# A change to a kernel

A Trainium2 kernel in raw Bass. Each change is traced through the code before it is run; then its result is given, and at the end why.

## The inputs

From the reference program:

~~~python
kernel_name = 'mk_hybrid_d1_jaxref_r8_379b2b'
~~~

The reference program's inputs, by name, type and shape:

~~~text
L0_attn_a_x: float32 [4, 512, 128]
L0_attn_a_Wq: float32 [128, 128]
L0_attn_a_Wk: float32 [128, 128]
L0_attn_a_Wv: float32 [128, 128]
L0_attn_a_Wo: float32 [128, 128]
L0_attn_a_bo: float32 [128]
L0_attn_b_A: float32 [256, 16]
L0_attn_b_Bm: float32 [256, 16]
L0_attn_b_Cm: float32 [16, 256]
L0_attn_b_Dv: float32 [256]
L0_attn_b_W_dt: float32 [256, 1]
L0_attn_b_conv_w: float32 [256, 1, 3]
L0_attn_b_W_in: float32 [512, 128]
L0_attn_b_W_out: float32 [128, 256]
L0_ffn_Wg: float32 [8, 128]
L0_ffn_bg: float32 [8]
L0_ffn_bias: float32 [8]
L0_ffn_W1: float32 [8, 512, 128]
L0_ffn_b1: float32 [8, 512]
L0_ffn_W2: float32 [8, 128, 512]
L0_ffn_b2: float32 [8, 128]
L0_ffn_Ws1: float32 [512, 128]
L0_ffn_bs1: float32 [512]
L0_ffn_Ws2: float32 [128, 512]
L0_ffn_bs2: float32 [128]
~~~

## The kernel

This version passes the check below. Parts that the changes do not touch are left out, as marked.

~~~python
from contextlib import ExitStack
import numpy as np
import concourse.bass as bass
from concourse import mybir
ALU = mybir.AluOpType
ACT = mybir.ActivationFunctionType
AX = mybir.AxisListType
F32 = mybir.dt.float32
F16 = mybir.dt.float16
I32 = mybir.dt.int32
BF16 = mybir.dt.bfloat16
P = 128
D = 128
B = 4
L = 512
TT = L // P
# ... lines 17 to 31 left out
HP = H // 2
PAIRS = B * HP
QUADS = PAIRS // 2
MAX_UNITS = ((0, 1), (2,), (3,))
PROB_UNITS = ((0,), (1,), (2, 3))
PROB_AT = (0, L, 2 * L - P)
PROBS = sum(L - P * j for j in range(TT))
STATS_IN = {0: 2, 7: 3}
TOPS_TO = [0, 0, 0, 1, 2, 4, 5, 6, 8, 9, 10, 12, 13, 14] + [16] * (PAIRS - 13)
# ... lines 41 to 43 left out
VW = 16
VS = 2 * VW + HD + 1
HALVES = ((0, 3), (1, 2))
Q = 4
# ... lines 48 to 61 left out
SLOTS_IN = {4: (1, 0, 6), 5: (1, 6, 12), **{8 * b - 6 + i: (b, 3 * i, 3 * i + 3) for b in (2, 3) for i in range(4)}}
FILL_ROWS = 4
FILLS_FROM = 2
EARLY_FILLS = 2 * (PAIRS - FILLS_FROM) - len(SLOTS_IN)
FFN_LINKS = 7
SCAN_LINKS = 9
X_SCALE = 2.0 ** 12
TOP = 2.0 ** 14
EXPONENT = 0x7F800000
TINY = 2.0 ** -60
RING = 3
def ring_order():
    order = [("xn", 0), ("q", 0), ("k", 0), ("v", 0)]
    order += [("S", 0, u) for u in range(3)]
    order += [("xn", 1), ("S", 1, 0), ("q", 1), ("S", 1, 1), ("S", 1, 2), ("k", 1)]
    for n in range(PAIRS):
        a, p = divmod(n, HP)
        ahead = n + 2 < PAIRS
        if ahead:
            order += [("S", n + 2, 0), ("S", n + 2, 1)]
        order += [("T", n, 0)]
# ... lines 83 to 90 stand in the diff
            order += [("wo", a - 1)]
# ... lines 92 to 98 stand in the diff
ROW = 2 * D + 4
SPARE = (E + 8) * P + 2
RESULTS = SPARE + 2 * B * L
TILES_OF = B * L // P
XG, GT, HT, YT, AT_GO = 7, 3, 3, 8, 16
LAG = 3
WT = 8
WROW = 2 * F
GROUPS = (0, 4, 13, 26, NT)
EXPERTS = (0, 13, 26, NT)
IN_RANGE = "a tile's expert is a count of at most E, its rows lie below E + 1 lists"
BIAS_ROWS = 3 * E * C
S_AT = TILES_OF
ROW_AT = S_AT + NT
BASE_AT = ROW_AT + NT
ONES_AT = BASE_AT + E
MOD_AT = ONES_AT + E
PART_AT = MOD_AT + C
TOK_AT = PART_AT + 3
FILL_AT = TOK_AT + B * TT
FILLS = E + ROWS // P - E * B * L // P
GRIDS = FILL_AT + ROW // 2 + 2 * (FILLS - 1)
NEAR = 2
# ... lines 122 to 131 left out
NORMS = 8
BANKS = 8
def bank_order():
    order = []
# ... lines 136 to 146 left out
        return [("gr", 0, b), ("rt", 0, b)]
    order += [("gx", 0, 0), ("gx", 0, 1), ("gg", 0, 0), ("gx", 0, 2), ("gg", 0, 1), ("gg", 0, 2)] + of_choice(0)
    order += of_shared(0, 0) + of_choice(1) + [("gx", 0, 3), ("gg", 0, 3)] + of_choice(2) + of_shared(0, 1) + of_choice(3)
    for b in range(B):
        order += [("sd", 0, b)]
        if b + 2 < B:
            order += of_shared(0, b + 2)
        order += [("ba", 0, b)]
    order += [("wa",), ("sw",)]
    order += of_tiles(0)
    def of_scan(name, b):
        return [(name, b, c) for c in range(2)]
    def half_shared(b, half):
        return of_shared(1, b)[2 * half:2 * half + 2]
    order += [("sx", 0), ("dt", 0)] + of_scan("xc", 0) + of_scan("y", 0) + [("sx", 1)] + of_scan("xc", 1) + [("dt", 1), ("sx", 2)]
    order += [("mo", 0)] + of_scan("y", 1) + [("sx", 3), ("gx", 1, 0), ("dt", 2), ("gg", 1, 0)] + of_scan("y", 2)
    order += half_shared(0, 0) + [("mo", 1), ("gr", 1, 0)] + half_shared(0, 1) + [("rt", 1, 0)] + of_scan("xc", 2)
    order += [("gx", 1, 1), ("sd", 1, 0), ("dt", 3), ("gg", 1, 1)] + half_shared(1, 0) + [("mo", 2)] + of_scan("y", 3)
    order += [("gr", 1, 1)] + half_shared(1, 1) + [("ba", 1, 0)] + of_scan("xc", 3) + [("gx", 1, 2), ("rt", 1, 1), ("sd", 1, 1)]
    order += [("gg", 1, 2)] + half_shared(2, 0) + [("mo", 3), ("gr", 1, 2)] + half_shared(2, 1) + [("ba", 1, 1), ("gx", 1, 3)]
    order += [("rt", 1, 2), ("gg", 1, 3)] + half_shared(3, 0) + [("sd", 1, 2), ("gr", 1, 3)] + half_shared(3, 1)
# ... lines 168 to 174 stand in the diff
    if unit[0] == "xc" or unit[0] == "su" and unit[1] == 1:
        return "wide"
    if unit[0] in ("sx", "dt", "mo") or unit[0] in ("gx", "gg", "gr", "rt", "sd", "ba") and unit[1] == 1:
        return "rest"
    return "all"
def homes():
    homes, in_ring, in_bank = {}, {ring: 0 for ring in RINGS}, [0] * BANKS
    for unit in bank_order():
        ring = ring_of(unit)
        bank = RINGS[ring][in_ring[ring] % len(RINGS[ring])]
        in_ring[ring] += 1
        in_bank[bank] += 1
        homes[unit] = (bank, in_bank[bank])
    return homes
HOMES = homes()
def bank_of(unit):
    return HOMES[unit][0]
def count_of(unit):
    return HOMES[unit][1]
def hybrid_block_kernel(nc, x_in, wqkv_in, wo_in, bo_in, w1_in, b1_in, w2_in, b2_in, wg_in, gate_rows_in,
                        a_in, bm_in, cm_in, dv_in, wdt_in, conv_in, win_in, win_rows_in, wout_in, b1e_in, grids_in,
                        counts_in,
                        cos_in, sin_in, fold_in, ident_dram, neg_eye_in, mask_qk_in, mask_kq_in, out):
    with ExitStack() as ctx:
        def sb(name, shape, dt=F32):
            return ctx.enter_context(nc.sbuf_tensor(name, shape, dt))
        def sem(name):
            return ctx.enter_context(nc.semaphore(name))
        ps = ctx.enter_context(nc.psum_tensor("ps", [P, 8, 512], F32))
        wqkv = sb("wqkv", [P, 5 * D])
        wo = sb("wo", [P, D])
# ... lines 206 to 252 left out
        max_words = sb("max_words", [P, 2, 2, TT])
        max_rows = sb("max_rows", [4 * TT, 2, P], BF16)
        v_flat = sb("v_tok", [P, 2 * TT * HP * VS + VW])
        v_tok = v_flat[:, 0:2 * TT * HP * VS].rearrange("p (a t g w) -> p a t g w", a=2, t=TT, g=HP)
        fold = sb("fold", [P, Q * VW])
# ... lines 258 to 261 left out
        weighed = sb("weighed", [P, L])
        rec = sb("rec", [P, TT, Q])
# ... lines 264 to 297 left out
        def part(t, at, shape, dt=F32):
# ... lines 299 to 301 left out
            flat = t[:, at:at + size]
            return (flat if dt == F32 else flat.bitcast(dt)).rearrange(f"p ({names}) -> p {names}", **sizes)
        tile_row, weight_row, tile_expert = (weighed[:, NT * i:NT * (i + 1)].bitcast(I32) for i in range(4, 7))
        which = part(weighed, 7 * NT, [NT, C], BF16)
        expert_of, tiles_past, first_row, list_end = (weighed[:, NT * i:NT * (i + 1)] for i in range(4))
# ... lines 307 to 353 left out
        slot_full = [sem(f"slot_full{s}") for s in range(RING)]
        slot_free = [sem(f"slot_free{s}") for s in range(RING)]
# ... lines 356 to 368 left out
        bounds_ready = sem("bounds_ready")
        scales_ready = sem("scales_ready")
        high_ready = sem("high_ready")
        low_ready = sem("low_ready")
        var_ready = sem("var_ready")
        rstd_ready = sem("rstd_ready")
        xna_ready = sem("xna_ready")
        ident16_ready = sem("ident16_ready")
        warm_ready = sem("warm_ready")
        wqkv_in_place = sem("wqkv_in_place")
        q_parts = sem("q_parts")
        first_k_parts = sem("first_k_parts")
        first_step = sem("first_step")
        parts_ready = sem("parts_ready")
        heads_set = sem("heads_set")
        tables_in = sem("tables_in")
        placed = sem("placed")
        split_done = sem("split_done")
        max_turned = sem("max_turned")
        max_copied = sem("max_copied")
        max_placed = [sem(f"max_placed{i}") for i in range(2)]
# ... lines 390 to 395 stand in the diff
        late_in = sem("late_in")
        goes_to_ready = sem("goes_to_ready")
        scale_rows_ready = sem("scale_rows_ready")
        zeroed = sem("zeroed")
        weights_stored = sem("weights_stored")
        wt_loaded = [sem(f"wt_loaded{i}") for i in range(WT)]
        post_step = sem("post_step")
        xf_ready = sem("xf_ready")
        rows_ready = sem("rows_ready")
        last_high_ready = sem("last_high_ready")
        last_rows_ready = sem("last_rows_ready")
        x16_ready = sem("x16_ready")
        sel_ready = sem("sel_ready")
        route_ready = sem("route_ready")
        idx_ready = sem("idx_ready")
        scattered = [sem(f"scattered{b}") for b in range(B)]
        map_ready = sem("map_ready")
        bias_ready = sem("bias_ready")
        own_high_ready = sem("own_high_ready")
        own_low_ready = sem("own_low_ready")
        xg_loaded = [sem(f"xg_loaded{i}") for i in range(XG)]
# ... lines 417 to 439 left out
        attn_loads = [(fold, fold_in), (neg_eye, neg_eye_in), (mask_qk, mask_qk_in),
                      (mask_kq, mask_kq_in), (wo, wo_in), (bo, bo_in)]
# ... lines 442 to 455 left out
        def hid16_of(b):
            return hid16_odd if b % 2 else hid16_even
        def routeT_of(r, b):
            return routeT4[:, b] if r == 0 else routeT
        def xrow_of(r, b):
            return xrow4[:, b] if r == 0 else xrow[:, b % 2]
        def xrow_words_of(r, b):
            return xrow4_words[:, b] if r == 0 else xrow_words[:, b % 2]
        block = ctx.enter_context(nc.Block())
        def whole(t):
            return t[:] if not isinstance(t, bass.AP) else t
        def whole_row(t):
            return t.rearrange("p e f -> p (e f)" if len(t.shape) == 3 else "p e c d -> p (e c d)")
        def piece_of(t, piece):
            return whole_row(t)[:, piece * PIECE:(piece + 1) * PIECE]
        PV_BANK = 6
        Q2_BANK = 7
        def slot_of(unit):
            return TURN[unit] % RING
        def bank(unit, k=0):
# ... lines 476 to 483 stand in the diff
            sp.dma_start(ident[:], ident_dram).then_inc(ident_in, 16)
            sp.dma_start(wqkv[:], wqkv_in).then_inc(wqkv_in_place, 16)
            sp.dma_start(cos, cos_in).then_inc(tables_in, 16)
            sp.dma_start(sin, sin_in).then_inc(tables_in, 16)
            sp.dma_start(x_all[:, 1], x_dram[1]).then_inc(x_loaded[1], 16)
            for dst, src in attn_loads:
                sp.dma_start(whole(dst), src).then_inc(consts_in, 16)
            def place(b, part, k, slot):
                sp.dma_start((q1T, kT)[k][slot::HD, b % 2], parts[:, part, k, :]).then_inc(placed, 16)
            sp.wait_ge(heads_set, 2)
            for k in range(2):
                sp.wait_ge((q_parts, first_k_parts)[k], 1)
                for slot in (Q_SLOTS, K_SLOTS)[k][0]:
                    place(0, 0, k, slot)
            for part in range(1, PARTS):
                sp.wait_ge(q_parts, part + 1)
                for slot in Q_SLOTS[part]:
                    place(0, part, 0, slot)
            for b in (2, 3):
                sp.dma_start(x_all[:, b], x_dram[b]).then_inc(x_loaded[b], 16)
            for dst, src in scan_loads:
                sp.dma_start(whole(dst), src).then_inc(scan_in, 16)
            def place_max(n):
                a, p = divmod(n, HP)
                sp.wait_ge(max_copied, n + 1)
                for w in range(2):
                    sp.dma_start(q1T[MAX_AT + w::W2, a % 2, p, :].rearrange("h (t k) -> h t k", t=TT),
                                 max_rows[w::2, n % 2, :]).then_inc(max_placed[n % 2], 16)
# ... lines 512 to 515 left out
            def place_some(b, start, end):
                sp.wait_ge(heads_set, 4)
                for part, k, slot in PLACINGS[start:end]:
# ... lines 519 to 522 left out
            for n in range(PAIRS):
# ... lines 524 to 542 left out
            def tiles(r):
# ... lines 544 to 547 left out
                def weights_from(s):
                    end = min([g for g in GROUPS if g > s])
                    weights_at.extend(numbers(weight_row[0:1, s:end], E * P))
                def rows_from(s):
                    end = min([g for g in GROUPS if g > s])
                    rows_at.extend(numbers(tile_row[0:1, s:end], ROWS - P))
# ... lines 554 to 600 left out
        def _(pool):
# ... lines 602 to 611 left out
            nc.gpsimd.memset(v_tok[:, :, :, :, 2 * VW + HD:2 * VW + HD + 1], 1.0).then_inc(pads_set, 1)
# ... lines 613 to 628 left out
            def rope(a):
                for name in ("q", "k"):
                    pool.wait_ge(slot_free[slot_of((name, a))], filled((name, a)))
                plain, swapped = (qk_rows[:, :, i, :] for i in range(2))
                x, rest = (t.rearrange("p t d -> p (t d)").rearrange("p (k l) -> p k l", k=2) for t in (rope_c[:], rope_s[:]))
# ... lines 634 to 636 left out
                link(nc.gpsimd.tensor_tensor(rest, swapped, sin.unsqueeze(1).broadcast_to([P, 2, L]), ALU.mult))
                link(nc.gpsimd.tensor_tensor(x, x, rest, ALU.add))
# ... lines 639 to 641 left out
                link(nc.gpsimd.tensor_tensor(rest, x, high, ALU.subtract))
                nc.gpsimd.tensor_copy(middle, rest).then_inc(parts_ready, 1)
                pool.wait_ge(parts_ready, done + 2)
                nc.gpsimd.tensor_tensor(low, rest, middle, ALU.subtract).then_inc(parts_ready, 1)
# ... lines 646 to 678 left out
            def combine(b):
                for t in range(TT):
                    pool.wait_ge(gathered[b * TT + t], 16)
                at = 2 * (b - NEAR)
                far_link(nc.gpsimd.tensor_tensor(yg[:, b], yg[:, b], wts[:, 0, b].unsqueeze(3).broadcast_to([P, TT, 2, D]), ALU.mult), at + 1)
                far_link(nc.gpsimd.tensor_tensor(yg[:, b, :, 0, :], yg[:, b, :, 0, :], yg[:, b, :, 1, :], ALU.add), at + 2)
# ... lines 685 to 688 left out
            def bias_table():
# ... lines 690 to 692 left out
                scaled, rest = (bias_tmp[rows, i * P:(i + 1) * P] for i in range(2))
# ... lines 694 to 696 left out
                link(nc.gpsimd.tensor_tensor(rest, scaled, high, ALU.subtract))
                link(nc.gpsimd.tensor_copy(low, rest))
                link(nc.gpsimd.tensor_tensor(rest, rest, low, ALU.subtract))
                link(nc.gpsimd.tensor_scalar(rest, rest, grids[rows, PART_AT + 2:PART_AT + 3], None, ALU.mult))
                link(nc.gpsimd.tensor_scalar(scaled, low, grids[rows, PART_AT + 1:PART_AT + 2], None, ALU.mult))
                link(nc.gpsimd.tensor_tensor(rest, rest, scaled, ALU.add))
                link(nc.gpsimd.tensor_scalar(scaled, high, grids[rows, PART_AT:PART_AT + 1], None, ALU.mult))
                nc.gpsimd.tensor_tensor(bias_rows[rows, :], rest, scaled, ALU.add).then_inc(bias_ready, 1)
            def split_rows(r, b):
                g = r * B + b
                pool.wait_ge(xf_ready, TT * (g + 1))
                if r == 0:
                    pool.wait_ge(pv_made, PAIRS - 1)
# ... lines 710 to 775 left out
        def _(act):
            def take(unit):
                act.wait_ge(slot_full[slot_of(unit)], filled(unit))
                return bank(unit)
            def cast(of, part):
                nc.scalar.copy(parts[:, part, of, :], (rope_c, rope_s)[part][:].rearrange("p t d -> p (t d)")[:, of * L:(of + 1) * L]
# ... lines 782 to 791 left out
                        nc.scalar.dma_start(kT[slot::HD, 0], parts[:, part, 1, :]).then_inc(placed, 16)
            def exps(n, u):
                of = take(("T", n, u))
                if u == 0 and n >= 2:
                    act.wait_ge(pv_made, n - 1)
                size = sum(L - P * j for j in PROB_UNITS[u])
                nc.scalar.activation(probs[:, n % 2, :, PROB_AT[u]:PROB_AT[u] + size], ps[:, of:of + 2, 0:size],
                                     ACT.Exp).then_inc(slot_free[slot_of(("T", n, u))], 1)
            def take_weighed(g):
                act.wait_ge(pv_made, 2 * g + 2)
                nc.scalar.copy(weighed[:], ps[:, PV_BANK, :]).then_inc(weighed_ready, 1)
            def pre_tokens(a):
                of = take(("xn", a))
                nc.scalar.copy(xnT[:], ps[:, of, :]).then_inc(slot_free[slot_of(("xn", a))], 1)
            def far_apply(a):
                act.wait_ge(slot_full[slot_of(("xn", a - 1))], filled(("xn", a - 1)))
                act.wait_ge(far_shift, a)
                for t in range(TT):
                    nc.scalar.activation(xn[:, t, :], x_all[:, a, t, :], ACT.Identity, bias=shift[:, a, t:t + 1],
                                         scale=rstd[:, a, t:t + 1]).then_inc(xna_ready, 1)
            def copy_max(n):
# ... lines 813 to 819 stand in the diff
                    act.wait_ge(parts_ready, PARTS * (a - 1))
                nc.scalar.activation(qk_rows[:, 0].rearrange("p s l -> p (s l)"), ps[:, of:of + 2, :].rearrange("p a l -> p (a l)"),
                                     ACT.Identity, scale=1.0 / HD).then_inc(slot_free[slot_of(("q", a))], 1)
            def pre_keys(a):
                of = take(("k", a))
                if a >= 2:
                    act.wait_ge(parts_ready, PARTS * (a - 1))
                nc.scalar.copy(qk_rows[:, 1].rearrange("p s l -> p (s l)"),
                               ps[:, of:of + 2, :].rearrange("p a l -> p (a l)")).then_inc(slot_free[slot_of(("k", a))], 1)
            def pre_values(a):
                of = take(("v", a))
                for q in range(2):
                    ins = nc.scalar.copy(v_tok[:, a % 2, :, :, 2 * VW * q:2 * VW * q + HD].rearrange("p t (g h) d -> p (t g) h d", h=2),
                                         ps[:, of, :].rearrange("p (g q h d) -> p q g h d", q=2, h=2, d=HD)[:, q])
                ins.then_inc(slot_free[slot_of(("v", a))], 1)
            def post_tokens(a):
                of = take(("at", a))
                nc.scalar.copy(attT[:], ps[:, of, :]).then_inc(slot_free[slot_of(("at", a))], 1)
            def take_high_weights(k, piece):
                raw, parts, scale = ((w1_raw, w1, up_scale), (w2_raw, w2, down_scale))[k]
                if k == 0 and piece == 0:
                    act.wait_ge(scales_ready, 1)
                raw, high = piece_of(raw, piece), piece_of(parts[:, 0], piece)
                nc.scalar.activation(high, raw, ACT.Identity, scale=scale[:]).then_inc(high_ready, 1)
            act.wait_ge(warm_ready, 1)
            nc.scalar.activation(attT[:, 0:1], weighed[:, 0:1], ACT.Exp)
            pre_tokens(0)
            first_parts()
            act.wait_ge(pads_set, 3)
            pre_values(0)
            far_apply(1)
            for dst, src in ffn_loads:
                nc.scalar.dma_start(whole(dst), src).then_inc(ffn_in, 16)
            pre_tokens(1)
            copy_max(0)
            pre_queries(1)
            pre_keys(1)
            for n in range(PAIRS):
# ... lines 858 to 866 stand in the diff
                    post_tokens(a - 1)
                if n in XN_IN:
                    pre_tokens(XN_IN[n])
                if n in Q_IN:
                    pre_queries(Q_IN[n])
                if n in K_IN:
                    pre_keys(K_IN[n])
                if n in V_IN:
                    pre_values(V_IN[n])
                if n in APPLY_IN:
                    far_apply(APPLY_IN[n])
                if n >= HIGH_FROM:
                    for piece in range(PIECES_TO[n - HIGH_FROM], PIECES_TO[n - HIGH_FROM + 1]):
                        take_high_weights(piece // PIECES, piece % PIECES)
            def take2(unit):
                act.wait_ge(bank_full[bank_of(unit)], count_of(unit))
                return bank_of(unit)
            def scan_constants():
                of = take2(("wa",))
                nc.scalar.copy(wa[:], ps[0:N, of, 0:1]).then_inc(bank_free[of], 1)
                of = take2(("sw",))
                nc.scalar.copy(step_w[:], ps[:, of, 0:STEP_AT + N]).then_inc(bank_free[of], 1)
            def tokens_T(b):
# ... lines 890 to 892 left out
                nc.scalar.copy(xnT2[:, b % 2, :], ps[:, of, :]).then_inc(bank_free[of], 1)
            def tokens_T_high(b):
                of = take2(("gx", 1, b))
                act.wait_ge(x16_ready, B + b - 1)
                nc.scalar.copy(xnT2[:, b % 2, :], ps[:, of, :]).then_inc(xnT_ready, 1)
# ... lines 898 to 900 left out
                nc.scalar.copy(x16T[:, b % 2, 0, :], ps[:, of, :]).then_inc(bank_free[of], 1)
# ... lines 902 to 914 left out
            def last_rows_high():
                act.wait_ge(xf_ready, TT * 2 * B)
                act.wait_ge(scattered[B - 3], 16 * 2 * TT * 2)
                nc.scalar.copy(xrow_of(1, B - 1)[:, :, 0:D], xf_of(1, B - 1)).then_inc(last_high_ready, 1)
# ... lines 919 to 951 left out
            def route_T(r, b):
# ... lines 953 to 957 left out
                nc.scalar.copy(routeT_of(r, b), ps[0:X, of, :]).then_inc(bank_free[of], 1)
# ... lines 959 to 977 left out
            def scan_first(b):
                of = take2(("sx", b))
                nc.scalar.copy(xsT[:, b, :], ps[:, of, :]).then_inc(bank_free[of], 1)
            def scan_step(b):
# ... lines 982 to 984 left out
                nc.scalar.copy(step, ps[STEP_AT:STEP_AT + N, of, :]).then_inc(step_ready, 1)
# ... lines 986 to 1001 left out
            take_weighed(QUADS - 1)
# ... lines 1003 to 1079 left out
        def _(pe):
            def give(unit):
                if filled(unit) > 1:
                    pe.wait_ge(slot_free[slot_of(unit)], filled(unit) - 1)
                return bank(unit)
            def read_by(unit):
                pe.wait_ge(slot_free[slot_of(unit)], filled(unit))
            def pre_tokens(a):
                to = give(("xn", a))
# ... lines 1089 to 1091 left out
                mm.then_inc(slot_full[slot_of(("xn", a))], 1)
            def pre_rows(a, name):
                to = give((name, a))
                read_by(("xn", a))
                at = 2 * D * ("q", "k").index(name)
                for i in range(2):
                    mm = pe.matmul(ps[:, to + i, :], wqkv[:, at + i * D:at + (i + 1) * D], xnT[:], start=True, stop=True)
                mm.then_inc(slot_full[slot_of((name, a))], 1)
            def pre_values(a):
                to = give(("v", a))
# ... lines 1102 to 1104 left out
                mm.then_inc(slot_full[slot_of(("v", a))], 1)
            def scores(n, u):
                a, p = divmod(n, HP)
                to = give(("S", n, u))
                if u == 0 and p == 0:
                    pe.wait_ge(placed, 16 * len(PLACINGS) * (a + 1))
                o = 0
                for t in MAX_UNITS[u]:
                    keys = P * (t + 1)
                    for h in range(2):
                        rows = slice(W2 * h, W2 * h + MAX_AT)
                        pe.matmul(ps[:, to + h, o:o + keys], q1T[rows, a % 2, p, t * P:(t + 1) * P],
                                  kT[rows, a % 2, p, 0:keys], start=True, stop=False)
                    for r in range(2):
                        for h in range(2):
                            rows = slice(W2 * h, W2 * h + W2)
                            mm = pe.matmul(ps[:, to + h, o + keys - P:o + keys], neg_eye[rows, r, :], mask_qk[rows, r, :],
                                           start=False, stop=(r == 1))
                    o += keys
                mm.then_inc(slot_full[slot_of(("S", n, u))], 1)
            def turn_max(n):
# ... lines 1126 to 1132 stand in the diff
                to = give(("T", n, u))
                if n == 0 and u == 0:
                    zero_products(ps[:, to, :], 8)
                if u == 0:
                    pe.wait_ge(max_placed[n % 2], 32 * (n // 2 + 1))
                o = 0
                for j in PROB_UNITS[u]:
                    size = L - P * j
                    for h in range(2):
                        rows = slice(W2 * h, W2 * h + MAX_AT + 2)
                        pe.matmul(ps[:, to + h, o:o + size], kT[rows, a % 2, p, j * P:(j + 1) * P],
                                  q1T[rows, a % 2, p, j * P:L], start=True, stop=False)
                    for r in range(2):
                        for h in range(2):
                            rows = slice(W2 * h, W2 * h + W2)
                            mm = pe.matmul(ps[:, to + h, o:o + P], neg_eye[rows, r, :], mask_kq[rows, r, :],
                                           start=False, stop=(r == 1))
                    o += size
                mm.then_inc(slot_full[slot_of(("T", n, u))], 1)
            def weigh_values(n):
                a, p = divmod(n, HP)
                if p == 0:
                    read_by(("v", a))
                if n == 0:
                    pe.wait_ge(pv_cleared, 1)
                if n >= 2 and n % 2 == 0:
                    pe.wait_ge(weighed_ready, n // 2)
                read_by(("T", n, 2))
                at = {j: PROB_AT[u] + sum(L - P * i for i in PROB_UNITS[u] if i < j) for u in range(3) for j in PROB_UNITS[u]}
                for j in range(TT):
                    half = 0 if j in HALVES[0] else 1
                    for h in range(2):
                        group = OW * (2 * half + h)
                        at_v = (((a % 2) * TT + j) * HP + p // 2 * 2 + h) * VS + VW * (p % 2)
                        mm = pe.matmul(ps[group:group + OW, PV_BANK, j * P:L],
                                       v_flat[:, at_v:at_v + OW],
                                       probs[:, n % 2, h, at[j]:at[j] + L - P * j],
# ... lines 1170 to 1183 stand in the diff
            def project(a):
                to = give(("wo", a))
                read_by(("at", a))
                for t in range(TT):
                    mm = pe.matmul(ps[:, to, t * D:(t + 1) * D], attT[:, t * P:(t + 1) * P], wo[:], start=True, stop=True)
                mm.then_inc(slot_full[slot_of(("wo", a))], 1)
            def zero_products(to, products):
                zeros = weighed[:].bitcast(BF16)
                for _ in range(products):
                    pe.matmul(to, zeros[:, 0:P], zeros[:, 0:L], start=True, stop=True, skip_group_check=True)
            def warm_up(products):
                zero_products(ps[:, Q2_BANK, :], products)
            pe.wait_ge(warm_ready, 1)
            warm_up(4)
            pe.wait_ge(x_loaded[0], 16)
            warm_up(3)
            pe.wait_ge(ident_in, 16)
            pe.wait_ge(var_ready, 1)
            warm_up(3)
            pre_tokens(0)
            warm_up(5)
# ... lines 1205 to 1217 left out
            for u in range(3):
                scores(0, u)
            pre_tokens(1)
            scores(1, 0)
            turn_max(0)
            pre_rows(1, "q")
            scores(1, 1)
            scores(1, 2)
            pre_rows(1, "k")
            for n in range(PAIRS):
                a, p = divmod(n, HP)
                ahead = n + 2 < PAIRS
                if ahead:
                    scores(n + 2, 0)
                    scores(n + 2, 1)
                if n + 1 < PAIRS:
                    turn_max(n + 1)
                if n >= 1:
                    weigh_values(n - 1)
                scores_T(n, 0)
# ... lines 1238 to 1246 stand in the diff
                    project(a - 1)
                if n in XN_IN:
                    pre_tokens(XN_IN[n])
                if n in Q_IN:
                    pre_rows(Q_IN[n], "q")
                if n in K_IN:
                    pre_rows(K_IN[n], "k")
                if n in V_IN:
                    pre_values(V_IN[n])
            weigh_values(PAIRS - 1)
            pe.wait_ge(scan_in, 16 * len(scan_loads))
            pe.wait_ge(ffn_in, 16 * len(ffn_loads))
            pe.wait_ge(low_ready, 2 * PIECES)
            given = [0]
            def give2(unit):
                assert AT[unit] == given[0], unit
                given[0] += 1
                if count_of(unit) > 1:
                    pe.wait_ge(bank_free[bank_of(unit)], count_of(unit) - 1)
                return bank_of(unit)
# ... lines 1267 to 1270 left out
            def stay_awake(to, products):
                for _ in range(products):
                    pe.matmul(ps[:, to, :], ident_f16[:], w1[:, 0, 0, :], start=True, stop=True, skip_group_check=True)
# ... lines 1274 to 1292 left out
            def gates(r, b):
# ... lines 1294 to 1300 left out
                pe.matmul(ps[:, to, 0:TT * E], ones[:], gate_rows[:].rearrange("r t e -> r (t e)"), start=True,
                          stop=False, skip_group_check=True)
                for t in range(TT):
                    mm = pe.matmul(ps[:, to, t * E:(t + 1) * E], xnT2[:, b % 2, t * P:(t + 1) * P], wg[:], start=False,
                                   stop=True, skip_group_check=True)
                full(("gg", r, b), mm)
            def ranks(r, b):
# ... lines 1308 to 1311 left out
                pe.matmul(ps[:, to, 0:TT * E], counts[:, 0, :], flat, start=True, stop=False, skip_group_check=True)
                for k in range(TT):
                    mm = pe.matmul(ps[:, to, (k + 1) * E:(TT + 1) * E], counts[:, 1, :], flat[:, 0:(TT - k) * E],
                                   start=False, stop=(k == TT - 1), skip_group_check=True)
# ... lines 1316 to 1343 left out
            def own_outputs(r, b):
                to = give2(("ba", r, b))
                read2(("rt", r, b))
                for t in range(TT):
                    pe.matmul(ps[:, to, t * D:(t + 1) * D], routeT_of(r, b)[:, t * P:(t + 1) * P], b2[:], start=(t == 0), stop=False,
                              skip_group_check=True)
                read2(("sd", r, b))
                for t in range(TT):
                    mm = pe.matmul(ps[:, to, t * D:(t + 1) * D], ownT[:, t * P:(t + 1) * P], ident[:], start=False, stop=True,
                                   skip_group_check=True)
                full(("ba", r, b), mm)
            def experts_of(s, end):
                return list(nc.values_load_multi_w_load_instructions(tile_expert[0:1, s:end], engines=[mybir.EngineType.PE], min_val=0, max_val=E,
                                                                     skip_runtime_bounds_check_because=IN_RANGE)[1])
            def tiles(r, expert):
# ... lines 1359 to 1378 left out
                def up(s):
                    n = r * NT + s
                    to = give2(("up", r, s))
                    pe.matmul(ps[:, to, :], bias_rows[0:BIAS_ROWS, :], which[0:BIAS_ROWS, s, :].unsqueeze(2).broadcast_to([BIAS_ROWS, C, P]),
                              start=True, stop=False, skip_group_check=True)
                    pe.wait_ge(wt_loaded[s % WT], 16 * (r * len(range(s % WT, NT, WT)) + s // WT + 1))
                    read2(("tr", r, s))
                    for c in range(C):
                        for w, v in PRODUCTS:
                            mm = pe.matmul(ps[:, to, c * P:(c + 1) * P], w1t[:, s % WT, w, c * P:(c + 1) * P], xgT[:, n % GT, v, :], start=False, stop=(v == 1), skip_group_check=True)
# ... lines 1389 to 1391 left out
                def down(s):
# ... lines 1393 to 1398 left out
                    for c in range(C):
                        parts = w2[:, :, bass.ds(expert[s], 1), c, :].rearrange("p w o d -> p w (o d)")
                        pe.matmul(halves, hid16_t[:, n % HT, 0, c * P:(c + 1) * P], parts, start=(c == 0), stop=False, skip_group_check=True)
                        mm = pe.matmul(halves[:, 0, :], hid16_t[:, n % HT, 1, c * P:(c + 1) * P], parts[:, 0, :], start=False,
                                       stop=(c == C - 1), skip_group_check=True)
# ... lines 1404 to 1445 left out
            def scan_direct(b):
                pe.wait_ge(win_dv_ready, 1)
                for c in range(2):
                    to = give2(("y", b, c))
                    read2(("sx", b))
                    pe.matmul(ps[:, to, :], win_dv[:, c * P:(c + 1) * P], xsT[:, b, :], start=True, stop=False, skip_group_check=True)
            def scan_outputs(b):
                pe.wait_ge(state_ready, b + 1)
                for c in range(2):
                    mm = pe.matmul(ps[:, bank_of(("y", b, c)), :], cm[:, c * P:(c + 1) * P], state[:, b % 2, :], start=False, stop=True,
                                   skip_group_check=True)
                    full(("y", b, c), mm)
            def scan_project_back(b):
                to = give2(("mo", b))
                stay_awake(to, 3)
                for c in (1, 0):
                    read2(("y", b, c))
                    for t in range(TT):
                        mm = pe.matmul(ps[:, to, t * D:(t + 1) * D], z_of(b)[:, c, t * P:(t + 1) * P], wout[:, c, :],
                                       start=(c == 1 and t == 0), stop=(c == 0), skip_group_check=True)
                full(("mo", b), mm)
            def choice(b):
                ranks(0, b)
                route_T(0, b)
            pe.wait_ge(max_copied, PAIRS)
            for u in range(3):
                read_by(("T", PAIRS - 1, u))
            tokens_T(0, 0)
            weighed_T(QUADS - 1)
            tokens_T(0, 1)
            gates(0, 0)
            post_tokens(B - 1)
            tokens_T(0, 2)
# ... lines 1479 to 1485 stand in the diff
            read_by(("wo", B - 1))
            route_T(0, 0)
            shared_up(0, 0)
            choice(1)
            tokens_T(0, 3)
            gates(0, 3)
            choice(2)
            shared_up(0, 1)
            choice(3)
            first_experts = []
            for b in range(B):
                shared_down(0, b)
                if b + 2 < B:
                    shared_up(0, b + 2)
                if b >= B - 2:
                    pe.wait_ge(map_ready, 1)
                    first_experts.extend(experts_of(EXPERTS[b - 2], EXPERTS[b - 1]))
                own_outputs(0, b)
            scan_constants()
            tiles(0, first_experts)
# ... lines 1506 to 1564 left out
        def _(dve):
# ... lines 1566 to 1575 left out
            def take(unit):
                dve.wait_ge(slot_full[slot_of(unit)], filled(unit))
                return bank(unit)
            measured = [0]
            def norm_stats(src, link, scale=1.0, of_tiles=False, minus=False):
                at = measured[0] % NORMS
# ... lines 1582 to 1590 left out
                nc.vector.tensor_scalar(mean[:, at], mean_sum[:], -0.5 if minus else 0.5, None, ALU.mult)
                link(nc.vector.scalar_tensor_tensor(mean_dif[:], mean_dif[:], 0.25 / scale ** 2, mean_dif[:], ALU.mult, ALU.mult))
                nc.vector.scalar_tensor_tensor(var_eps[:, at], sq_sum[:], 1.0 / (D * scale ** 2), mean_dif[:], ALU.mult,
# ... lines 1594 to 1599 left out
            def rope_first():
                x, rest = (t.rearrange("p t d -> p (t d)").rearrange("p (k l) -> p k l", k=2) for t in (rope_c[:], rope_s[:]))
                ready = (q_parts, first_k_parts)
                for k, name in enumerate(("q", "k")):
                    of = take((name, 0))
                    scale = (1.0 / HD, 1.0)[k]
                    nc.vector.scalar_tensor_tensor(x[:, k], ps[:, of, :], scale, cos, ALU.mult, ALU.mult)
                    nc.vector.scalar_tensor_tensor(rest[:, k], ps[:, of + 1, :], scale, sin, ALU.mult, ALU.mult
                                                   ).then_inc(slot_free[slot_of((name, 0))], 1)
                    dve.wait_ge(slot_free[slot_of((name, 0))], filled((name, 0)))
                    nc.vector.tensor_tensor(x[:, k], x[:, k], rest[:, k], ALU.add).then_inc(first_step, 1)
                for k in range(2):
                    dve.wait_ge(ready[k], 1)
                    nc.vector.tensor_tensor(rest[:, k], x[:, k], parts[:, 0, k, :], ALU.subtract).then_inc(first_step, 1)
                for k in range(2):
                    dve.wait_ge(ready[k], 2)
                    nc.vector.tensor_tensor(parts[:, 2, k, :], rest[:, k], parts[:, 1, k, :], ALU.subtract).then_inc(ready[k], 1)
            def row_max(n, u):
                a, p = divmod(n, HP)
                of, o = take(("S", n, u)), 0
                for t in MAX_UNITS[u]:
                    keys = P * (t + 1)
                    ins = nc.vector.tensor_reduce(max_words[:, n % 2, :, t], ps[:, of:of + 2, o:o + keys],
                                                  AX.X, ALU.max)
                    o += keys
                ins.then_inc(slot_free[slot_of(("S", n, u))], 1)
            def split_max(n):
                for u in range(3):
                    dve.wait_ge(slot_free[slot_of(("S", n, u))], filled(("S", n, u)))
                halves = max_words[:, n % 2].bitcast(BF16).rearrange("p h (t w) -> p h t w", w=2)
# ... lines 1630 to 1643 stand in the diff
                nc.vector.tensor_tensor(x_all[:, a].rearrange("p t d -> p (t d)"), ps[:, of, :],
                                        x_all[:, a].rearrange("p t d -> p (t d)"),
                                        ALU.add).then_inc(slot_free[slot_of(("wo", a))], 1)
            steps = [0]
            def prep(ins):
                steps[0] += 1
                ins.then_inc(prep_step, 1)
                dve.wait_ge(prep_step, steps[0])
            def find_tops(k, piece):
                n = k * PIECES + piece
                if n == 0:
                    dve.wait_ge(ffn_in, 16 * len(ffn_loads))
                nc.vector.tensor_reduce(tops_part[:, n:n + 1], piece_of((w1_raw, w2_raw)[k], piece), AX.X, ALU.max,
                                        apply_absolute_value=True).then_inc(tops_part_ready, 1)
            def join_tops():
                dve.wait_ge(tops_part_ready, 2 * PIECES)
                nc.vector.tensor_reduce(tops[:, 0:2], tops_part[:].rearrange("p (k n) -> p k n", k=2), AX.X, ALU.max)
                nc.vector.tensor_reduce(tops[:, 2:3], b1[:], AX.X, ALU.max,
                                        apply_absolute_value=True).then_inc(tops_found, 1)
            def take_low_weights(k, piece):
                raw, parts, scale = ((w1_raw, w1, up_scale), (w2_raw, w2, down_scale))[k]
# ... lines 1665 to 1698 left out
            nc.vector.memset(weighed[:], 0.0).then_inc(warm_ready, 1)
# ... lines 1700 to 1715 left out
            for n in range(PAIRS):
                a, p = divmod(n, HP)
                ahead = n + 2 < PAIRS
# ... lines 1719 to 1941 left out
            divide(QUADS - 1)
# ... lines 1943 to 1946 left out
            dve.wait_ge(slot_free[slot_of(("wo", B - 1))], filled(("wo", B - 1)))
# ... lines 1948 to 2014 left out
def shape_constants():
# ... lines 2016 to 2038 left out
    return {
        "grids": grids, "counts": np.stack([later, np.ones((P, P))], 1).astype(mybir.dt.np(BF16)),
        "cos": table(cos), "sin": table(sin),
        "fold": np.tile(np.eye(Q * VW, dtype=np.float32).reshape(2, 2, VW, Q * VW).transpose(1, 0, 2, 3).reshape(Q * VW, Q * VW), (2, 1)),
# ... lines 2043 to 2050 left out
def kernel(**inputs):
# ... lines 2052 to 2058 left out
    arrays = {
# ... lines 2060 to 2062 left out
        "wo": a["L0_attn_a_Wo"].T,
# ... lines 2064 to 2092 left out
~~~

## The check

Each version is built for the chip and then run in the instruction-level simulator with its race detector on. The run must end, and the outputs must be finite and agree with the reference within bounds. A version can fail by a data race, a semaphore race, a deadlock, NaN or inf, wrong values, a read of memory that it has not written, or a refusal by the build. The simulator fills memory that was never written with NaN and refuses most reads of bytes that still belong to an earlier tile.

## Change 1, to the kernel above

~~~diff
--- before.py
+++ after.py
@@ -83,8 +83,6 @@
         if ahead:
             order += [("S", n + 2, 2)]
         order += [("T", n, 1), ("T", n, 2)]
-        if n >= 2 and n % 2 == 0:
-            order += [("w", n // 2 - 1)]
         if a >= 1 and p == 1:
             order += [("at", a - 1)]
         if a >= 1 and p == 2:
@@ -92,7 +90,7 @@
         for name, steps in (("xn", XN_IN), ("q", Q_IN), ("k", K_IN), ("v", V_IN)):
             if n in steps:
                 order += [(name, steps[n])]
-    return order + [("w", QUADS - 1), ("at", B - 1), ("wo", B - 1)]
+    return order + [("at", B - 1), ("wo", B - 1)]
 TURN = {unit: i for i, unit in enumerate(ring_order())}
 NT = 2 * B * L // P + E - 1
 ROWS = 17 * 1024
@@ -168,7 +166,7 @@
     order += [("ba", 1, 2), ("rt", 1, 3), ("sd", 1, 3), ("ba", 1, 3)]
     return order + list(of_tiles(1))
 AT = {unit: i for i, unit in enumerate(bank_order())}
-RINGS = {"all": (7, 1, 3, 5, 6, 2, 4, 0), "y": (0, 1), "wide": (2, 3, 4), "rest": (5, 6, 7)}
+RINGS = {"all": (1, 3, 5, 7, 6, 2, 4, 0), "y": (0, 1), "wide": (2, 3, 4), "rest": (5, 6, 7)}
 def ring_of(unit):
     if unit[0] == "y":
         return "y"
@@ -390,6 +388,8 @@
         pv_cleared = sem("pv_cleared")
         pv_made = sem("pv_made")
         weighed_ready = sem("weighed_ready")
+        sums_full = sem("sums_full")
+        sums_free = sem("sums_free")
         bias_added = sem("bias_added")
         bank_full = [sem(f"bank_full{i}") for i in range(BANKS)]
         bank_free = [sem(f"bank_free{i}") for i in range(BANKS)]
@@ -476,8 +476,10 @@
             return 2 * slot_of(unit) + k
         def filled(unit):
             return TURN[unit] // RING + 1
-        def half_bank(n):
-            return ps[:, Q2_BANK, (n % 2) * (L // 2):(n % 2 + 1) * (L // 2)].bitcast(BF16)
+        def max_columns(n):
+            return ps[0:4 * TT, Q2_BANK, (n % 2) * (P // 2):(n % 2 + 1) * (P // 2)].bitcast(BF16)
+        def sums_at(start, end):
+            return ps[:, Q2_BANK, L // 2 + start:L // 2 + end]
         @block.sync
         def _(sp):
             sp.dma_start(x_all[:, 0], x_dram[0]).then_inc(x_loaded[0], 16)
@@ -813,7 +815,7 @@
                 act.wait_ge(max_turned, n + 1)
                 if n >= 2:
                     act.wait_ge(max_placed[n % 2], 32 * (n // 2))
-                nc.scalar.copy(max_rows[:, n % 2, :], half_bank(n)[0:4 * TT, 0:P]).then_inc(max_copied, 1)
+                nc.scalar.copy(max_rows[:, n % 2, :], max_columns(n)).then_inc(max_copied, 1)
             def pre_queries(a):
                 of = take(("q", a))
                 if a >= 2:
@@ -858,9 +860,9 @@
                 a, p = divmod(n, HP)
                 if n + 1 < PAIRS:
                     copy_max(n + 1)
-                exps(n, 0)
                 if n >= 2 and n % 2 == 0:
                     take_weighed(n // 2 - 1)
+                exps(n, 0)
                 exps(n, 1)
                 exps(n, 2)
                 if a >= 1 and p == 1:
@@ -1126,7 +1128,9 @@
                 pe.wait_ge(split_done, n + 1)
                 if n >= 2:
                     pe.wait_ge(max_copied, n - 1)
-                pe.transpose(half_bank(n)[0:4 * TT, 0:P], max_words[:, n % 2].bitcast(BF16).rearrange("p h k -> p (h k)"),
+                if n >= 4:
+                    pe.wait_ge(sums_free, (n - 2) // 2)
+                pe.transpose(max_columns(n), max_words[:, n % 2].bitcast(BF16).rearrange("p h k -> p (h k)"),
                              ident16[:]).then_inc(max_turned, 1)
             def scores_T(n, u):
                 a, p = divmod(n, HP)
@@ -1170,14 +1174,17 @@
                                        start=(p % 2 == 0 and j == HALVES[half][0]), stop=(j == HALVES[half][1]), skip_group_check=True)
                 mm.then_inc(pv_made, 1)
             def weighed_T(g):
-                to = give(("w", g))
+                if g >= 1:
+                    pe.wait_ge(sums_free, g)
+                pe.wait_ge(max_copied, min(2 * g + 4, PAIRS))
                 pe.wait_ge(weighed_ready, g + 1)
                 for t in range(TT):
-                    mm = pe.matmul(ps[:, to, t * Q * VW:(t + 1) * Q * VW], weighed[:, t * P:(t + 1) * P], fold[:], start=True, stop=True)
-                mm.then_inc(slot_full[slot_of(("w", g))], 1)
+                    mm = pe.matmul(sums_at(t * Q * VW, (t + 1) * Q * VW), weighed[:, t * P:(t + 1) * P], fold[:], start=True, stop=True,
+                                   skip_group_check=True)
+                mm.then_inc(sums_full, 1)
             def post_tokens(a):
                 to = give(("at", a))
-                read_by(("w", 4 * a + 3))
+                pe.wait_ge(sums_free, 4 * a + 4)
                 for t in range(TT):
                     mm = pe.transpose(ps[:, to, t * P:(t + 1) * P], att[:, t, :], ident[:])
                 mm.then_inc(slot_full[slot_of(("at", a))], 1)
@@ -1238,9 +1245,9 @@
                 if ahead:
                     scores(n + 2, 2)
                 scores_T(n, 1)
-                scores_T(n, 2)
                 if n >= 2 and n % 2 == 0:
                     weighed_T(n // 2 - 1)
+                scores_T(n, 2)
                 if a >= 1 and p == 1:
                     post_tokens(a - 1)
                 if a >= 1 and p == 2:
@@ -1479,7 +1486,7 @@
             pe.wait_ge(weighed_ready, QUADS)
             gates(0, 1)
             project(B - 1)
-            read_by(("w", QUADS - 1))
+            pe.wait_ge(sums_free, QUADS)
             gates(0, 2)
             read_by(("at", B - 1))
             ranks(0, 0)
@@ -1630,14 +1637,14 @@
                 nc.vector.tensor_tensor(halves[:, :, :, 0], max_words[:, n % 2], halves[:, :, :, 1], ALU.subtract).then_inc(split_done, 1)
             def divide(g):
                 a, q = divmod(g, 4)
-                of = take(("w", g))
+                dve.wait_ge(sums_full, g + 1)
                 if q == 0 and a >= 1:
                     dve.wait_ge(slot_full[slot_of(("at", a - 1))], filled(("at", a - 1)))
-                sums = ps[:, of, 0:TT * Q * VW].rearrange("p (t h w) -> p t h w", t=TT, h=Q)
+                sums = sums_at(0, TT * Q * VW).rearrange("p (t h w) -> p t h w", t=TT, h=Q)
                 core_link(nc.vector.reciprocal(rec[:], sums[:, :, :, HD]))
                 nc.vector.tensor_tensor(att[:, :, Q * q * HD:Q * (q + 1) * HD].rearrange("p t (h d) -> p t h d", h=Q),
                                         sums[:, :, :, 0:HD], rec[:].unsqueeze(3).broadcast_to([P, TT, Q, HD]),
-                                        ALU.mult).then_inc(slot_free[slot_of(("w", g))], 1)
+                                        ALU.mult).then_inc(sums_free, 1)
             def attention_post(a):
                 of = take(("wo", a))
                 dve.wait_ge(bias_added, a + 1)
~~~

### Trace

1. The diff, hunk by hunk.
 - `ring_order`: every `("w", g)` unit leaves the three-slot ring.
 - `RINGS["all"]`: (7,1,3,5,6,2,4,0) becomes (1,3,5,7,6,2,4,0).
 - New semaphores `sums_full`, `sums_free`.
 - `half_bank` becomes `max_columns` (16 partitions, 64 fp32 columns per parity) and `sums_at` (columns 256 upward), both in bank 7.
 - `copy_max` reads `max_columns(n)`.
 - ACT: `take_weighed` moves ahead of `exps(n, 0)`.
 - `turn_max`: an added wait on `sums_free`.
 - `weighed_T`: writes bank 7, new waits, increments `sums_full`. `post_tokens` waits `sums_free`.
 - PE loop: `weighed_T` moves ahead of `scores_T(n, 2)`.
 - Tail: `sums_free` replaces a `read_by`.
 - `divide`: waits `sums_full`, reads `sums_at`, increments `sums_free`.

2. Sizes. `post_tokens(a)` used `("w", 4 * a + 3)`, so QUADS = 16, PAIRS = 32, HP = 8. `max_columns` covers fp32 columns 0-63 or 64-127, viewed as 128 bf16. The sums are TT * Q * VW = 256 columns, 256 to 511, which end exactly at the bank's end. Each matmul writes 64 columns. The transpose writes aligned pairs at unit step. All legal.

3. `has_written` in bank 7: does a `start=True` of the fold matmul or a transpose spoil a partial sum? The Trainium skill's PSUM page says such a start clears bits over the whole bank and not data. Every bank 7 write here is a single `start`/`stop` product or a transpose, and nothing accumulates, so data in the other columns survives.

4. PE write against ACT read in bank 7. The same page makes any two engines in one bank and quadrant a collision, even at disjoint columns. `weighed_T(g)` runs in iteration n = 2g+2 and waits `max_copied >= min(2 * g + 4, PAIRS)`. For g = 0 that is 4, so copies 0 to 3 are done, and `turn_max(3)` is the last turn issued. For g = 7 (n = 16) it is 18, the last turn being 17. For g = 14 and 15 it is 32. All closed.

5. `turn_max(m)` against `copy_max(m-1)`: the direct wait covers only copy m-2. PE issues `scores(m+1, 1)` before it, whose slot was last T(m-2,1) when nothing is inserted. That was freed by `exps(m-2, 1)`, which follows `copy_max(m-1)` on ACT, a strict FIFO. For m = 31 no scores precede it in iteration 30, yet `scores_T(29, 2)` already waited for T(29,0), whose exp follows `copy_max(30)`. Extra units in between only make the ring predecessor later. Ordered.

6. DVE read of the sums. `divide(g)` starts after `sums_full >= g+1`. For g up to 13 the next PE write to bank 7 is `turn_max(2g+4)`, waiting `(2g+2)//2 = g+1`. For m = 4 that is 1, for m = 5 also 1, for m = 31 it is 14, with `weighed_T(14)` still to come. ACT copies of later turns follow those turns, so ACT and DVE reads never overlap. Each of the new semaphores has one incrementing engine in FIFO order.

7. Does the new wait in `turn_max` close a cycle? Before, w(g)'s slot was reused at the latest by T(2g+3,0) in the plain stretch, so `divide(g)` had to precede `row_max(2g+5, 2)` in DVE order. The new wait sits just before that T, after `scores(2g+5, 0)` and `(.., 1)` are issued. On ACT only `copy_max(2g+4)` stands in between. No DVE wait needing that copy is printed; lines 1719-1941 are out. No cycle follows.

8. ACT move: `take_weighed(g)` waits `pv_made` 2g+2 = n, produced by `weigh_values(n-1)`, which PE issues before `scores_T(n, 0)`. Before it ACT needs only `turn_max(n+1)`, issued earlier still. `weighed_T` then waits `weighed_ready` g+1, available without T(n,2). The reads of `weighed` by `weighed_T(g-1)` precede those `pv_made` matmuls in PE order. Closed.

9. Removing 16 units shifts the turns of the units behind them. Count: the prologue has 4 + 3 + 6 = 13; S is 30 * 3 = 90; T is 96; `at` and `wo` for three batches are 6; xn, q, k for batches 2 and 3 and v for 1 to 3 are 9 (the step tables are left out, but each unit must exist once). Sum 214. So `("at", 3)` has turn 214, slot 1, bank 2, and `("wo", 3)` has turn 215, slot 2, bank 4. Before, w(15), at, wo had turns 229, 230, 231: banks 2, 4, 0.

10. The tail. The `give2` order is gx0, gx1, gg0, gx2, gg1, gg2, gr0, rt0, thus banks 1, 3, 5, 7, 6, 2, 4, 0. Each has count 1, so `give2` waits for nothing.
 - Banks 1, 3, 5: all three T(31,u) were read.
 - Bank 7 for gx2: `post_tokens(3)` waited `sums_free` 16 first.
 - Bank 6 for gg1: `weighed_ready` QUADS.
 - Bank 2 for gg2: it held `at(3)`, and `project(3)` does `read_by(("at", 3))` earlier. Closed.

11. Bank 4 for gr0: it now holds `wo(3)`, read on DVE by `attention_post(3)`. `ranks(0, 0)` is issued after `read_by(("at", B - 1))` but before `read_by(("wo", B - 1))`, which still stands before `route_T(0, 0)` (bank 0). That order fitted the old banks at = 4, wo = 0. With the new ones, the write to bank 4 has no printed wait for the reader of `wo(3)`.

12. Could another wait order it? `ranks` needs DVE's choice for batch 0; its waits (1308-1311) and the DVE order between `divide(QUADS - 1)` and the `wo` wait (1943-1946) are left out. The choice for batch 0 depends on gates(0,0), issued before `post_tokens(3)`, and does not depend on `wo(3)`. If DVE makes that choice while `wo(3)` is on its way, nothing orders the two accesses.

13. Weighing: bank 7 sharing is closed by `max_copied` and `sums_free`. The one open place is bank 4 in the tail, where the printed guard comes after the write that needs it. Overwriting `wo(3)` during its DVE read would be reported as a race before any wrong value. The forecast is a PSUM race there, with real doubt because of the unseen DVE order.

Verdict before the run: it fails with a data race (chance of passing: 45 in 100).

### Result

The version failed with a data race.

~~~text
PsumBankConflict: PSUM bank conflict (core 0): DVE READ(ps) and the earlier PE WRITE(ps) both use PSUM bank 4, partitions 0-31, and nothing orders them: the earlier instruction is PE instruction #2076 and engine DVE is only synchronized with PE instructions through #2062.
Prior Instruction I-6544 :  PE Matmult out=[dt.float32@ps_set+2072:[[4096, 128], [1, 16]]] in=[dt.bfloat16@sel_set:[[32, 128], [1, 16]], dt.bfloat16@counts_set+128:[[256, 128], [1, 128]]] start_tensor_calc=False stop_tensor_calc=False tile_size=(128, 128) tile_position=(0, 0) 
Current Instruction I-12486 : DVE TensorTensor wait:S[bias_added]>=4 out=[dt.float32@x_all_set+1536:[[2048, 128], [1, 512]]] in=[dt.float32@ps_set+2048:[[4096, 128], [1, 512]], dt.float32@x_all_set+1536:[[2048, 128], [1, 512]]] op=AluOpType.add  update:S[slot_free2]++1
~~~

## Trying a fix

Step 11 found it. Bank 4 is wo(3), which `attention_post(3)` reads as I-12486; I-6544, PE #2076, is a product of `ranks(0, 0)`. The repair moves the existing `read_by(("wo", B - 1))` before that call and leaves every bank assignment alone.

~~~diff
--- before.py
+++ after.py
@@ -1490,6 +1490,6 @@
             gates(0, 2)
             read_by(("at", B - 1))
+            read_by(("wo", B - 1))
             ranks(0, 0)
-            read_by(("wo", B - 1))
             route_T(0, 0)
             shared_up(0, 0)
~~~

PE now waits for the increment of `slot_free2` on the reading add before any product enters bank 4. A cycle is the new risk, but the message has DVE reach that add needing PE only through #2062, before `ranks(0, 0)`, so the wait can be met. `route_T` stays behind it. The remaining doubt is the rotated `RINGS["all"]` in later, partly unseen stages that this failure may have hidden. Chance of passing: 87 in 100.

The patched version passed the check.

The patched version passed, so the earlier wait is met without deadlock, and the doubt over the later stages is answered for the simulator; it was not run on a chip. The patch cures the fault and keeps all of change 1. It gives up `ranks(0, 0)` running ahead of the add, which a shared bank forbids. Exchanging the final 4 and 0 of `RINGS["all"]` is another possible repair; it also moves later units between those banks, and it was not run.

## Why change 1 failed

The PSUM page of the Trainium skill gives the rule: two engines may not use one bank and quadrant unordered, whatever the columns. Before the change, bank 4 held `at(3)`, guarded ahead of `ranks`, and `wo(3)` lay in bank 0, guarded ahead of `route_T`. A chip could be harmed too, depending on timing: `PSUM_COLLISION` with wrong reads, or projection sums overwritten before they are read (not run).

The trace in hindsight. The trace's forecast was right. Step 11 decided it, resting on the turn count of step 9, which agrees with the semaphore that the message names. Step 12 rested on left-out lines, the waits in `ranks` and the DVE order, and kept the doubt open; the message settles it against the change. Step 7 also left the DVE loop unseen; the patched version passes with the same `sums_free` wait in `turn_max`, so no deadlock arises there in the simulator. The bank 7 sharing closed in steps 4 to 6 is likewise unchanged in that passing version.

To carry over. When units leave a rotating ring, recompute the slot and bank of the last units, and check that each first write of the next phase to those banks is ordered, by a direct wait or transitively, after the last access by another engine to the same bank and quadrant.
